# A change to a kernel

A Trainium2 kernel in raw Bass. Each change is traced through the code before it is run; then its result is given, and at the end why.

## The inputs

From the reference program:

~~~python
kernel_name = 'mk_decoder_postln_d1_seqx_r8_951b7f'
~~~

The reference program's inputs, by name, type and shape:

~~~text
x: float32 [32, 64, 256]
ctx_512: float32 [32, 64, 64]
L0_attn_Wq: float32 [256, 256]
L0_attn_Wk: float32 [256, 256]
L0_attn_Wv: float32 [256, 256]
L0_attn_Wg: float32 [256, 256]
L0_attn_Wp: float32 [256, 256]
L0_xattn_Wq: float32 [2048, 256]
L0_xattn_w_kc_q: float32 [16, 128, 192]
L0_xattn_w_kc_kv: float32 [16, 128, 64]
L0_xattn_W_qr: float32 [16, 192, 64]
L0_xattn_W_kr: float32 [16, 64, 64]
L0_xattn_Wo: float32 [256, 2048]
L0_ffn_gate_weight: float32 [32, 256]
L0_ffn_gate_up_proj: float32 [32, 192, 256]
L0_ffn_down_proj: float32 [32, 256, 96]
L0_ffn_layer_alpha: float32 []
~~~

## The kernel

This version passes the check below. Parts that the changes do not touch are left out, as marked.

~~~python
from contextlib import ExitStack
import numpy as np
import concourse.bass as bass
from concourse import mybir
F32 = mybir.dt.float32
F32R = mybir.dt.float32r
I32 = mybir.dt.int32
ALU = mybir.AluOpType
ACT = mybir.ActivationFunctionType
AX = mybir.AxisListType.X
P = 128
D = 256
KC = D // P
SEQ = 64
TOKENS = 32 * SEQ
TILES = 4
BT = TILES * P
BLOCKS = TOKENS // BT
SEQS = BT // SEQ
PAIRS = 8
DC = 64
DQ = 192
HALF = DQ // 2
EXPERTS = 32
# ... lines 25 to 27 left out
GROUP = 4
ROWS = GROUP * INTER // P
SHARE = INTER // ROWS
GROUPS = EXPERTS // GROUP
GW = GROUP * INTER
LN_EPS = 1e-5
RMS_EPS = float(np.finfo(np.float32).eps)
RSQRT_SEED = 1597463007.0
def build(nc, a, out, c_dram):
    ctx = ExitStack()
    sb = lambda stack, name, shape, dt=F32: stack.enter_context(nc.sbuf_tensor(name, shape, dt))
    sem = lambda name: ctx.enter_context(nc.semaphore(name))
    x2T_all = sb(ctx, "x2T_all", [P, KC, TOKENS])
    c_all = sb(ctx, "c_all", [P, BLOCKS * TILES, EXPERTS])
    ident = sb(ctx, "ident", [P, P])
    att = ExitStack()
    w_hi = sb(att, "w_hi", [P, 4, KC, D], F32R)
# ... lines 45 to 51 stand in the diff
    wp = sb(att, "wp", [P, KC, D])
    xb = sb(att, "xb", [P, TILES, D])
    xn = sb(att, "xn", [P, TILES, D])
    xT_hi = sb(att, "xT_hi", [P, KC, BT], F32R)
    xT_lo = sb(att, "xT_lo", [P, KC, BT], F32R)
    st = sb(att, "st", [P, BT])
# ... lines 58 to 69 stand in the diff
    rev_index = sb(att, "rev_index", [P, EXPERTS])
    alpha = sb(att, "alpha", [P, 1])
    small = sb(att, "small", [P, 160])
    stats = sb(att, "stats", [P, TILES, 6])
    rt = sb(att, "rt", [P, 4, TILES, EXPERTS])
    top = sb(att, "top", [P, TILES, TOPK])
    rs = sb(att, "rs", [P, 8, TILES])
# ... lines 77 to 83 left out
    qT, kT, gT = qkgv[:, 0:2], qkgv[:, 2:4], qkgv[:, 4:6]
    v = qkgv[:, 6:8].rearrange("p a (t d) -> p (a t) d", d=D)
    e = prod[:, 0:4, :].rearrange("p (k a) n -> p k (a n)", k=2)
    flat = roped[:, :, :, :].rearrange("p a b n -> p (a b n)")
# ... lines 88 to 100 stand in the diff
    f_hi = sb(ffn, "f_hi", [P, 2, KC * 2 * GW + ROWS * D], F32R)
    f_lo = sb(ffn, "f_lo", [P, 2, KC * 2 * GW + ROWS * D], F32R)
    cT = sb(ffn, "cT", [P, TOKENS])
    cb = sb(ffn, "cb", [P, 2, TOKENS])
    y_hi = sb(ffn, "y_hi", [P, KC, TOKENS], F32R)
    y_lo = sb(ffn, "y_lo", [P, KC, TOKENS], F32R)
    sg = sb(ffn, "sg", [P, 2, BT])
    su = sb(ffn, "su", [P, 2, BT])
    hc = sb(ffn, "hc", [P, 2, BT])
    h_hi = sb(ffn, "h_hi", [P, 3, BT], F32R)
    h_lo = sb(ffn, "h_lo", [P, 3, BT], F32R)
    res = sb(ffn, "res", [P, BLOCKS, TILES, D])
    fst = sb(ffn, "fst", [P, TILES, 6])
    fsm = sb(ffn, "fsm", [P, 24])
    fscale = sb(ffn, "fscale", [P, BLOCKS, 2, TILES])
# ... lines 116 to 122 left out
        return w[:, o:o + P]
    def down(w, j, m):
        o = GU + j * D + m * P
        return w[:, o:o + P]
# ... lines 127 to 133 stand in the diff
    s_const, s_raw1, s_raw2, s_raw3 = map(sem, ("const_loaded", "raw_a_loaded", "raw_m_loaded", "raw_u_loaded"))
    s_whi, s_wlo = sem("w_hi_ready"), sem("w_lo_ready")
    s_zero = sem("zeros_ready")
    s_aps, s_ahi, s_alo = sem("a_in_psum"), sem("a_hi_ready"), sem("a_lo_ready")
    s_mps, s_m = sem("m_in_psum"), sem("m_ready")
# ... lines 139 to 155 left out
    s_q, s_rp, s_rope = sem("q_big_in_psum"), sem("rope_products_ready"), sem("roped_ready")
    s_qr, s_lq = sem("latent_q_in_psum"), sem("latent_q_ready")
# ... lines 158 to 161 left out
    s_x2t, s_x2T = sem("x2T_in_psum"), sem("x2T_ready")
    s_lg = sem("logits_in_psum")
    s_lsub, s_lexp, s_c = sem("logits_shifted"), sem("logits_exp_ready"), sem("routing_ready")
# ... lines 165 to 178 left out
    class Own:
        def __init__(self, eng, s):
            self.eng, self.s, self.n = eng, s, 0
        def step(self, ins):
            ins.then_inc(self.s, 1)
# ... lines 184 to 191 left out
    def split_matmuls(pe, dst, l_hi, l_lo, r_hi, r_lo, first, last, check=False):
        pe.matmul(dst, l_hi, r_hi, start=first, stop=False, skip_group_check=check)
        pe.matmul(dst, l_hi, r_lo, start=False, stop=False, skip_group_check=check)
        return pe.matmul(dst, l_lo, r_hi, start=False, stop=last, skip_group_check=check)
# ... lines 196 to 218 left out
    C_BANKS = (6, 7, 5, 4)
    def turn_c(pe, n):
# ... lines 221 to 224 left out
        for t in range(TILES):
            src = rt[:, 3, t, :] if n == LAST else c_all[:, TILES * n + t, :]
            mm = pe.transpose(ps[0:EXPERTS, C_BANKS[n], t * P:(t + 1) * P], src, ident[:])
        mm.then_inc(s_ctp, 1)
    def cT_out(act, n):
        act.wait_ge(s_q, 24 * BLOCKS)
        act.wait_ge(s_ctp, n + 1)
        act.activation(cT[0:EXPERTS, cols(n)], ps[0:EXPERTS, C_BANKS[n], :], ACT.Copy).then_inc(s_cT, 1)
    def y_hi_out(act, n):
        src = x2T[:] if n == LAST else x2T_all[:, :, cols(n)]
        if n == LAST:
            act.wait_ge(s_x2T, 4 * BLOCKS)
# ... lines 237 to 239 left out
        act.activation(y_hi[:, :, cols(n)], src, ACT.Copy).then_inc(s_yhi, 1)
    def y_lo_out(pool, n):
        src = x2T[:] if n == LAST else x2T_all[:, :, cols(n)]
        pool.wait_ge(s_yhi, n + 1)
        pool.tensor_tensor(y_lo[:, :, cols(n)], src, y_hi[:, :, cols(n)].bitcast(F32), ALU.subtract).then_inc(s_ylo, 1)
    def f_hi_out(act, w, part):
        s = slice(part * 768, (part + 1) * 768)
        act.activation(f_hi[:, w, s], f_raw[:, w, s], ACT.Copy).then_inc(s_fhi, 1)
# ... lines 248 to 252 left out
    def f_lo_part(dve, w, g, part):
        dve.wait_ge(s_fhi, g * 3 + part // 2 + 1)
        s = slice(part * 384, (part + 1) * 384)
        ins = dve.tensor_tensor(f_lo[:, w, s], f_raw[:, w, s], f_hi[:, w, s].bitcast(F32), ALU.subtract)
        if part == F_PARTS - 1:
            ins.then_inc(s_flo, 1)
# ... lines 259 to 273 left out
    def ffn_scalar(act, x2T_out):
        def body(it, first, last):
            base = it * STEPS
            def hi(k):
# ... lines 278 to 280 left out
                act.activation(h_hi[:, k % 3], hc[:, k % 2], ACT.Copy).then_inc(s_hhi, 1)
            for k in range(STEPS):
# ... lines 283 to 285 left out
                act.activation(sg[:, k % 2], bank(2 * (k % 2)), ACT.Silu).then_inc(s_sg, 1)
# ... lines 287 to 291 left out
                if first and k == LOGITS_STEP:
                    act.wait_ge(s_lsub, BLOCKS)
# ... lines 294 to 325 left out
    def ffn_sync(sp, keep_x2):
# ... lines 327 to 329 left out
        def load_c(w, g, n):
            rows = c_dram[g, :, cols(n)].unsqueeze(1).broadcast_to((GROUP, SHARE, BT))
            sp.dma_start(cb[:, w, cols(n)], rows).then_inc(s_cb[w][n], 16)
        def store_c(n):
            sp.wait_ge(s_cT, n + 1)
            sp.dma_start(c_dram.rearrange("g e t -> (g e) t")[:, cols(n)], cT[0:EXPERTS, cols(n)]).then_inc(s_cdram, 16)
# ... lines 336 to 338 left out
        sp.wait_ge(s_qr, PAIRS * BLOCKS)
# ... lines 340 to 355 left out
        for n in range(BLOCKS):
            sp.wait_ge(s_res, TILES * (n + 1) - 2 * (n == LAST))
# ... lines 358 to 361 left out
    def ffn_vector(dve, own, shift_logits, route):
        dve.sem_inc(s_acc, 1)
        def final_norm(n, part):
# ... lines 365 to 370 left out
            else:
# ... lines 372 to 377 left out
                dve.scalar_tensor_tensor(out=fscale[:, n, 1], in0=fmv[:, :, 0], scalar=-1.0, in1=fscale[:, n, 0],
                                         op0=ALU.mult, op1=ALU.mult).then_inc(s_scale, 1)
                dve.wait_ge(s_scale, n + 1)
        def body(it, first, last):
# ... lines 382 to 384 left out
            def accumulate(nb):
# ... lines 386 to 390 left out
                dve.tensor_tensor(acc[:, :, cols(n)], acc[:, :, cols(n)], ps[:, 6:8, :], ALU.add).then_inc(s_acc, 1)
            for k in range(STEPS):
# ... lines 393 to 397 left out
                dve.tensor_tensor(su[:, k % 2], sg[:, k % 2], bank(2 * (k % 2) + 1), ALU.mult).then_inc(s_su, 1)
# ... lines 399 to 403 left out
                dve.tensor_tensor(hc[:, k % 2], su[:, k % 2], cb[:, w, cols(n)], ALU.mult).then_inc(s_hc, 1)
# ... lines 405 to 418 left out
            if last:
# ... lines 420 to 426 left out
                for t in (2, 3):
                    dve.tensor_scalar(res[:, LAST, t], y[:, t], fmv[:, t, 0:1], fscale[:, LAST, 0, t:t + 1],
                                      ALU.subtract, ALU.mult).then_inc(s_res_end, 1)
        over_groups(dve, body)
    def ffn_tensor(pe, turn_x2, logits):
        def body(it, first, last):
            base = it * STEPS
            def up(k):
# ... lines 435 to 447 left out
                for gu, s in ((0, s_g), (1, s_up)):
                    for kc in range(KC):
                        mm = split_matmuls(pe, bank(f + gu), gate_up(f_hi[:, w], kc, gu, j), gate_up(f_lo[:, w], kc, gu, j),
                                           y_hi[:, kc, cols(n)], y_lo[:, kc, cols(n)], kc == 0, kc == KC - 1)
                    mm.then_inc(s, 1)
            def dn(k):
                w, n, j = place(k)
                pe.wait_ge(s_hlo, base + k + 1)
                if first and k == 0:
                    pe.wait_ge(s_r2, 4 * BLOCKS)
                    pe.wait_ge(s_x2T, 4 * BLOCKS)
                if j == 0:
                    pe.wait_ge(s_acc, it * NB + k // ROWS + 1)
                for m in range(KC):
                    mm = split_matmuls(pe, bank(6 + m), down(f_hi[:, w], j, m), down(f_lo[:, w], j, m),
                                       h_hi[:, k % 3], h_lo[:, k % 3], j == 0, j == ROWS - 1)
                mm.then_inc(s_d, 1)
            def turn_out(n):
                pe.wait_ge(s_acc, GROUPS * BLOCKS - BLOCKS + n + 2)
                if n == 1:
                    pe.wait_ge(s_res, TILES)
# ... lines 469 to 471 left out
                for t in range(TILES):
                    for m in range(KC):
                        c = n * BT + t * P
                        mm = pe.transpose(ps[:, f + t // 2, (t % 2) * D + m * P:(t % 2) * D + (m + 1) * P],
                                          acc[:, m, c:c + P], ident[:])
                mm.then_inc(s_ft, 1)
            for k in range(STEPS):
# ... lines 479 to 481 left out
                if first and k == X2_STEP:
                    pe.wait_ge(s_x2T, 4 * BLOCKS - 2)
                    turn_x2(LAST, 2, 7)
                    pe.wait_ge(s_ct, 8 * BLOCKS)
                    turn_x2(LAST, 3, 5)
                if first and k == LOGITS_STEP:
                    logits(LAST, LAST_LOGITS)
# ... lines 489 to 501 left out
    LAST = BLOCKS - 1
# ... lines 503 to 512 left out
    def _(sp):
        def load_x(b):
            sp.dma_start(xb[:], a["x"][b]).then_inc(s_xb, 16)
        def load_kv(b):
            for h in range(2):
                sp.dma_start(kv[64 * h:64 * h + 64, :, :], a["ctx_512"][b]).then_inc(s_kv, 16)
        load_x(0)
# ... lines 520 to 534 stand in the diff
        sp.dma_start(raw_kcq, a["L0_xattn_w_kc_q"]).then_inc(s_raw1, 16)
        sp.dma_start(raw_wq, a["L0_xattn_Wq"]).then_inc(s_raw1, 16)
        sp.wait_ge(s_wlo, 4)
        sp.dma_start(raw_kv, a["L0_xattn_w_kc_kv"]).then_inc(s_raw3, 16)
# ... lines 539 to 545 stand in the diff
            sp.dma_start(x2T_all[:, :, bass.ts(b, BT)], x2T[:]).then_inc(s_kept, 16)
        def keep_c(b):
            sp.wait_ge(s_c, b + 1)
            sp.dma_start(c_all[:, bass.ts(b, TILES), :], rt[:, 3, :, :]).then_inc(s_kept, 16)
# ... lines 550 to 560 left out
            keep_c(b)
        next_kv(LAST - 1)
        keep_x2(LAST - 1)
        keep_c(LAST - 1)
# ... lines 565 to 574 stand in the diff
            for lo, src in ((0, 32), (32, 0)):
                sink = ropek[:, 1, lo:lo + 32].unsqueeze(1).broadcast_to((P, SEQS, 32))
                pool.tensor_tensor(kt[:, :, lo:lo + 32], kv[:, :, src:src + 32], sink, ALU.mult).then_inc(s_kprod, 1)
            pool.wait_ge(s_kprod, 3 * b + 2)
            pool.tensor_tensor(kv[:], kv[:], cosk, ALU.mult).then_inc(s_kprod, 1)
        def diagonal(b):
            pool.wait_ge(s_kprod, 3 * b + 3)
            for h in range(2):
                r = slice(64 * h, 64 * h + 64)
# ... lines 584 to 587 left out
        def linear(b):
            rope_kv(b)
            diagonal(b)
        def pairs(b, later, following):
# ... lines 592 to 598 stand in the diff
                    pool.tensor_tensor(roped[:, p % 2, k], prod[:, 2 * k], prod[:, 2 * k + 1], ALU.add)\
                        .then_inc(s_rope, 1)
        def cross(b, following):
            if following:
# ... lines 603 to 613 left out
    def _(act):
        def squares(b):
            act.wait_ge(s_xb, 16 * b + 16)
            for t in range(TILES):
                act.activation(xn[:, t], xb[:, t], ACT.Square, accum_out=ss[:, t:t + 1]).then_inc(s_ss, 1)
        def xT_hi_out(b, m, s_in, s_done):
            act.wait_ge(s_in, 2 * b + m + 1)
            act.activation(xT_hi[:, m], bank((6, 7)[m]), ACT.Copy).then_inc(s_done, 1)
        def tanh(b, i):
            act.wait_ge(s_pj, 8 * b + i + 1)
            act.activation(qkgv[:, (0, 1, 2, 3, 6, 7, 4, 5)[i]], bank(6 + i % 2), ACT.Tanh, scale=0.5).then_inc(s_th, 1)
        def x2T_out(b, t, f):
            act.wait_ge(s_x2t, 4 * b + t + 1)
            if t == 0:
                act.wait_ge(s_kept, 32 * b + 1)
            act.activation(x2T[:, :, t * P:(t + 1) * P],
                           ps[:, f, 0:KC * P].rearrange("p (c s) -> p c s", c=KC), ACT.Copy).then_inc(s_x2T, 1)
        def bdT_out(b, i):
            act.wait_ge(s_bdt, 2 * b + i + 1)
            act.activation(bdT[:, 4 * i:4 * i + 4, :].rearrange("p s n -> p (s n)"), bank(KV_BANKS[i]), ACT.Copy)\
                .then_inc(s_bdT, 1)
        def a_hi_out(k):
            p, kc = k // KC, k % KC
            act.wait_ge(s_aps, k + 1)
            act.activation(a_hi[:, kc, p, :], ps[:, k % 4, 0:384], ACT.Copy).then_inc(s_ahi, 1)
        def linear(b):
            squares(b)
            def w_hi_out(i):
                act.wait_ge(s_raw0[i], 16)
                act.activation(w_hi[:, i], raw_w[i], ACT.Copy).then_inc(s_whi, 1)
            w_hi_out(0)
            xT_hi_out(b, 0, s_xt, s_xthi)
            xT_hi_out(b, 1, s_xt, s_xthi)
            for i in range(1, 4):
# ... lines 648 to 656 stand in the diff
                a_hi_out(k)
            tanh(b, 6)
            tanh(b, 7)
            for k in range(4, 16):
                a_hi_out(k)
            for i in range(PAIRS // 2):
                act.wait_ge(s_ups, i + 1)
                act.activation(u_w[:, 2 * i:2 * i + 2, :], bank(4 + i % 2).rearrange("p (r d) -> p r d", d=D), ACT.Copy)\
                    .then_inc(s_u, 1)
            xT_hi_out(b, 0, s_x1t, s_x1hi)
            xT_hi_out(b, 1, s_x1t, s_x1hi)
            bdT_out(b, 0)
            bdT_out(b, 1)
# ... lines 670 to 684 stand in the diff
                    act.wait_ge(s_x1c, b + 1)
                    squares(b + 1)
        def cross(b, following):
# ... lines 688 to 693 left out
            def turned(t):
                act.wait_ge(s_tp, 4 * b + t + 1)
                act.activation(at[:, t % 2], ps[:, 2:4, :].rearrange("p k (r s) -> p (k r) s", s=P), ACT.Copy)\
                    .then_inc(s_at, 1)
            def context(t):
                for h in range(2):
                    act.wait_ge(s_av, 8 * b + 2 * t + h + 1)
                    act.activation(ct[:, :, 64 * h:64 * h + 64], bank(4 + h).rearrange("p (r s) -> p r s", s=SEQ),
                                   ACT.Copy).then_inc(s_ct, 1)
            xout = lambda t: x2T_out(b, t, 5 if following else 7)
# ... lines 704 to 759 left out
    def _(dve):
# ... lines 761 to 778 left out
        def rms(b):
# ... lines 780 to 784 left out
            for t in range(TILES):
                dve.tensor_scalar(xn[:, t], xb[:, t], nt[:, 1, t:t + 1], None, ALU.mult).then_inc(s_xn, 1)
        def xT_lo_out(b, m, s_in, s_done):
            dve.wait_ge(s_in, 2 * b + m + 1)
            dve.tensor_tensor(xT_lo[:, m], bank(6 + m), xT_hi[:, m].bitcast(F32), ALU.subtract).then_inc(s_done, 1)
        def silu(b, i):
            dve.wait_ge(s_th, 8 * b + i + 1)
            dst = qkgv[:, (0, 1, 2, 3, 6, 7)[i]]
            dve.scalar_tensor_tensor(out=dst, in0=dst, scalar=1.0, in1=bank(6 + i % 2), op0=ALU.add, op1=ALU.mult)\
                .then_inc(s_pa, 1)
        def masked(b):
            dve.wait_ge(s_st, b + 1)
            dve.tensor_tensor(st[:].rearrange("p (t n) -> p t n", n=P), bank(6).rearrange("p (t n) -> p t n", n=P),
                              mask[:].unsqueeze(1).broadcast_to((P, TILES, P)), ALU.mult).then_inc(s_sm, 1)
        def gated(b, m):
            dve.wait_ge(s_ot, 2 * b + m + 1)
            dve.scalar_tensor_tensor(out=gT[:, m], in0=gT[:, m], scalar=1.0, in1=bank((7, 6)[m]),
                                     op0=ALU.add, op1=ALU.mult).then_inc(s_og, 1)
        def residual1(b, i):
            dve.wait_ge(s_y, 2 * b + i + 1)
            dve.scalar_tensor_tensor(
                out=xn[:, 2 * i:2 * i + 2], in0=bank(7 - i).rearrange("p (t n) -> p t n", n=D), scalar=1.0 / 16,
                in1=xb[:, 2 * i:2 * i + 2], op0=ALU.mult, op1=ALU.add).then_inc(s_r1, 1)
        def norm1(b):
            dve.wait_ge(s_r1, 2 * b + 2)
            own.need()
            norm_rows(xn, 0, TILES, s_x1)
        def a_lo_out(k):
            p, kc = k // KC, k % KC
            dve.wait_ge(s_ahi, k + 1)
            dve.tensor_tensor(a_lo[:, kc, p, :], ps[:, k % 4, 0:384], a_hi[:, kc, p, :].bitcast(F32), ALU.subtract)\
                .then_inc(s_alo, 1)
        def linear(b):
            rms(b)
            def w_lo_out(i):
                dve.wait_ge(s_whi, i + 1)
                dve.tensor_tensor(w_lo[:, i], raw_w[i], w_hi[:, i].bitcast(F32), ALU.subtract).then_inc(s_wlo, 1)
# ... lines 822 to 841 left out
            xT_lo_out(b, 0, s_x1hi, s_x1lo)
            xT_lo_out(b, 1, s_x1hi, s_x1lo)
            dve.wait_ge(s_tables, 4 * 16)
# ... lines 845 to 854 stand in the diff
                if following and p == 6:
# ... lines 856 to 884 stand in the diff
                dve.wait_ge(s_sc, 8 * b + 2 * t + i + 1)
                sc = heads(bank(i))
                m = mx[:, t % 2, 8 * i:8 * i + 8]
# ... lines 888 to 890 left out
                dve.tensor_tensor(heads(e[:, t % 2, i * 512:(i + 1) * 512]), sc, bc(m, SEQ), ALU.subtract)\
                    .then_inc(s_sub, 1)
        def normalise(b, t, halves=(0, 1)):
            for i in halves:
# ... lines 895 to 901 left out
                dve.tensor_tensor(w, w, bc(sm[:, 1, 8 * i:8 * i + 8], SEQ), ALU.mult).then_inc(s_nrm, 1)
        def residual2(b, t, f):
# ... lines 904 to 906 left out
            dve.tensor_tensor(x1[:, t], ps[:, f, 0:D], x1[:, t], ALU.add).then_inc(s_r2, 1)
        def norm2(b, t):
            dve.wait_ge(s_r2, 4 * b + t + 1)
            own.need()
            norm_rows(x1, t, 1, s_x2)
        r0, r1, r2, r3 = (rt[:, k] for k in range(4))
        row = lambda k: rs[:, k, :]
        rb = lambda k: bc(row(k), EXPERTS)
# ... lines 915 to 920 left out
        def shift_logits(b, place):
# ... lines 922 to 925 left out
            dve.tensor_tensor(r0, lg, rb(0), ALU.subtract).then_inc(s_lsub, 1)
        def route(b, part):
# ... lines 928 to 970 left out
            else:
# ... lines 972 to 978 left out
                dve.tensor_tensor(r3, r2, rb(2), ALU.mult).then_inc(s_c, 1)
# ... lines 980 to 1034 left out
    def _(pe):
        def turn_x(b, m, s_in, s_done):
            for t in range(TILES):
                pe.wait_ge(s_in, 4 * b + t + 1)
                mm = pe.transpose(ps[:, 6 + m, t * P:(t + 1) * P], xn[:, t, m * P:(m + 1) * P], ident[:])
            mm.then_inc(s_done, 1)
        def projection(b, i):
# ... lines 1042 to 1046 left out
            if w == 2:
                for t in (2 * m, 2 * m + 1):
                    s = slice(t * P, (t + 1) * P)
                    for kc in range(KC):
                        mm = split_matmuls(pe, ps[:, 6 + m, (t % 2) * D:(t % 2 + 1) * D], xT_hi[:, kc, s],
                                           xT_lo[:, kc, s], w_hi[:, w, kc, :], w_lo[:, w, kc, :],
                                           kc == 0, kc == KC - 1)
            else:
                s = slice(m * P, (m + 1) * P)
                for kc in range(KC):
                    mm = split_matmuls(pe, bank(6 + m), w_hi[:, w, kc, s], w_lo[:, w, kc, s], xT_hi[:, kc, :],
                                       xT_lo[:, kc, :], kc == 0, kc == KC - 1)
            mm.then_inc(s_pj, 1)
        def self_scores(b):
            pe.wait_ge(s_th, 8 * b + 7)
            for t in range(TILES):
                s = slice(t * P, (t + 1) * P)
                for kc in range(KC):
                    mm = pe.matmul(ps[:, 6, s], kT[:, kc, s], qT[:, kc, s], start=kc == 0, stop=kc == KC - 1)
            mm.then_inc(s_st, 1)
        def self_context(b, m):
# ... lines 1068 to 1071 left out
            for t in range(TILES):
                s = slice(t * P, (t + 1) * P)
                mm = pe.matmul(ps[:, 7 - m, s], v[:, t, m * P:(m + 1) * P], st[:, s], start=True, stop=True)
            mm.then_inc(s_ot, 1)
        def attn_out(b, i):
            pe.wait_ge(s_og, 2 * b + 2)
            for t in (2 * i, 2 * i + 1):
                for kc in range(KC):
                    mm = pe.matmul(ps[:, 7 - i, (t % 2) * D:(t % 2 + 1) * D], gT[:, kc, t * P:(t + 1) * P],
                                   wp[:, kc, :], start=kc == 0, stop=kc == KC - 1)
            mm.then_inc(s_y, 1)
        def turn_kv(b, i, f):
            pe.wait_ge(s_bd, 2 * b + 2)
            for q in range(4 * i, 4 * i + 4):
# ... lines 1086 to 1098 stand in the diff
            for k in range(k0, k1):
                p, kc = k // KC, k % KC
                if k >= 4:
# ... lines 1102 to 1114 stand in the diff
            for i in range(PAIRS // 2):
                if i >= 2:
                    pe.wait_ge(s_u, i - 1)
                for p in (2 * i, 2 * i + 1):
                    for h in range(2):
                        mm = pe.matmul(ps[64 * h:64 * h + 64, 4 + i % 2, (p % 2) * D:(p % 2 + 1) * D],
                                       raw_kv[:, 2 * p + h, :], raw_wo[:, 2 * p + h, :], start=True, stop=True)
                mm.then_inc(s_ups, 1)
        def turn_x2(b, t, f):
            pe.wait_ge(s_x2, 4 * b + t + 1)
            for m in range(KC):
                mm = pe.transpose(ps[:, f, m * P:(m + 1) * P], x1[:, t, m * P:(m + 1) * P], ident[:])
            mm.then_inc(s_x2t, 1)
        def logits(b, place):
            pe.wait_ge(s_x2T, 4 * b + 4)
            for t in range(TILES):
                for kc in range(KC):
                    mm = pe.matmul(place[:, t * EXPERTS:(t + 1) * EXPERTS], x2T[:, kc, t * P:(t + 1) * P],
                                   gate_w[:, kc, :], start=kc == 0, stop=kc == KC - 1)
            mm.then_inc(s_lg, 1)
        def linear(b):
# ... lines 1136 to 1160 left out
            pe.wait_ge(s_u, PAIRS // 2)
            pe.wait_ge(s_alo, PAIRS * KC)
            turn_kv(b, 0, KV_BANKS[0])
            turn_kv(b, 1, KV_BANKS[1])
            pe.wait_ge(s_tables, 4 * 16)
            pe.sem_inc(s_kept, 1)
        def pairs(b, later, following):
# ... lines 1168 to 1206 stand in the diff
            def scores(t):
                pe.wait_ge(s_rp, 24 * b + 24)
                for p in range(PAIRS):
                    if t >= 1 and p % 4 == 0:
                        pe.wait_ge(s_sub, 8 * b + 2 * t - 1 + p // 4)
                    if t == 0:
                        pe.wait_ge(s_lq, 8 * b + p + 1)
                    for h in range(2):
                        mm = pe.matmul(ps[64 * h:64 * h + 64, p // 4, (p % 4) * P:(p % 4 + 1) * P],
                                       lq[:, p, t * P + 64 * h:t * P + 64 * h + 64], bdT[:, 2 * t + h, :],
                                       start=True, stop=True)
                    if p % 4 == 3:
                        mm.then_inc(s_sc, 1)
            def turn(t):
                for p in range(PAIRS):
                    if p % 4 == 0:
                        pe.wait_ge(s_nrm, 8 * b + 2 * t + p // 4 + 1)
                    mm = pe.transpose(ps[:, 2 + p // 4, (p % 4) * P:(p % 4 + 1) * P], e[:, t % 2, p * P:(p + 1) * P],
                                      ident[:])
                mm.then_inc(s_tp, 1)
            def context(t):
# ... lines 1228 to 1232 left out
                for h in range(2):
                    if following and t == 3 and h == 1:
                        pe.wait_ge(s_x2T, 4 * b + 2)
                    if not following and t >= 1:
                        pe.wait_ge(s_ct, 8 * b + 2 * t)
                    pe.matmul(bank(4 + h), bd[:, 2 * t + h, :], at[:, t % 2, :, 64 * h:64 * h + 64],
                              start=True, stop=True).then_inc(s_av, 1)
            def project(t):
# ... lines 1241 to 1244 left out
                for p in range(PAIRS):
                    mm = pe.matmul(ps[:, f, 0:D], ct[:, p, :], u_w[:, p, :], start=p == 0, stop=p == PAIRS - 1)
                mm.then_inc(s_uo, 1)
            def xout(t):
                if following:
                    pe.wait_ge(s_ct, 8 * b + 6)
                if t >= 1:
                    pe.wait_ge(s_x2T, 4 * b + t)
                turn_x2(b, t, 5 if following else 7)
            if following:
                pe.wait_ge(s_lq, 8 * b + 7)
                turn_x(n, 0, s_xn, s_xt)
                pe.wait_ge(s_lq, 8 * b + 8)
# ... lines 1258 to 1296 left out
            else:
                pe.wait_ge(s_lq, 8 * b + 7)
                turn_c(pe, 0)
                pe.wait_ge(s_lq, 8 * b + 8)
                turn_c(pe, 1)
                pe.wait_ge(s_rp, 24 * b + 24)
# ... lines 1303 to 1322 left out
        ffn_tensor(pe, turn_x2, logits)
    ctx.close()
def _constants():
    f = np.float32
    c = {"ident": np.eye(P, dtype=f)}
    j, i = np.arange(P)[:, None], np.arange(P)[None, :]
    c["mask"] = ((j // SEQ == i // SEQ) & (j <= i)).astype(f)
    def table(dim):
        inv = (f(1.0) / np.power(f(10000.0), np.arange(0, dim, 2, dtype=f) / f(dim))).astype(f)
# ... lines 1332 to 1343 stand in the diff
    c["rev_index"] = np.tile(np.arange(EXPERTS, 0, -1, dtype=f)[None], (P, 1))
    return c
def kernel(**inputs):
    import concourse.bacc as bacc
# ... lines 1348 to 1363 stand in the diff
                            .transpose(0, 1, 3, 2, 4).reshape(GROUPS, P, ROWS * D),
        "L0_ffn_layer_alpha": x["L0_ffn_layer_alpha"].reshape(1, 1),
        **_constants(),
    }
    nc = bacc.Bacc("TRN2", target_bir_lowering=False, num_devices=1)
    arrays = {n: np.ascontiguousarray(v) for n, v in lay.items()}
    aps = {n: nc.dram_tensor("in_" + n, v.shape, mybir.dt.from_np(v.dtype), kind="ExternalInput").ap()
           for n, v in arrays.items()}
    out = nc.dram_tensor("out", (BLOCKS, P, TILES, D), F32, kind="ExternalOutput").ap()
    c_dram = nc.dram_tensor("routing", (GROUPS, GROUP, TOKENS), F32).ap()
    build(nc, aps, out, c_dram)
    got = run(nc, [{"in_" + n: v for n, v in arrays.items()}], core_ids=[0]).results[0]["out"]
    return np.ascontiguousarray(got.transpose(0, 2, 1, 3)).reshape(32, SEQ, D)
~~~

## The check

Each version is built for the chip and then run in the instruction-level simulator with its race detector on. The run must end, and the outputs must be finite and agree with the reference within bounds. A version can fail by a data race, a semaphore race, a deadlock, NaN or inf, wrong values, a read of memory that it has not written, or a refusal by the build. The simulator fills memory that was never written with NaN and refuses most reads of bytes that still belong to an earlier tile.

## Change 1, to the kernel above

~~~diff
--- before.py
+++ after.py
@@ -45,7 +45,7 @@
     w_lo = sb(att, "w_lo", [P, 4, KC, D], F32R)
     a_hi = sb(att, "a_hi", [P, KC, PAIRS, 3 * P], F32R)
     a_lo = sb(att, "a_lo", [P, KC, PAIRS, 3 * P], F32R)
-    m_w = sb(att, "m_w", [P, PAIRS, 3 * P])
+    m_w = sb(att, "m_w", [P, PAIRS, 4 * DC])
     ropeq = sb(att, "ropeq", [P, 6, SEQ])
     ropek = sb(att, "ropek", [P, 2, DC])
     mask = sb(att, "mask", [P, P])
@@ -58,12 +58,12 @@
     qkgv = sb(att, "qkgv", [P, PAIRS, BT])
     lq = sb(att, "lq", [P, PAIRS, BT])
     u_w = sb(att, "u_w", [P, PAIRS, D])
-    roped = sb(att, "roped", [P, 2, 3, BT])
+    roped = sb(att, "roped", [P, 2, 4, BT])
     kv = sb(att, "kv", [P, SEQS, DC])
     kt = sb(att, "kt", [P, SEQS, DC])
     bd = sb(att, "bd", [P, SEQS, P])
     bdT = sb(att, "bdT", [P, SEQS, P])
-    prod = sb(att, "prod", [P, 6, BT])
+    prod = sb(att, "prod", [P, 4, BT])
     x1 = sb(att, "x1", [P, TILES, D])
     x2T = sb(att, "x2T", [P, KC, BT])
     gate_w = sb(att, "gate_w", [P, KC, EXPERTS])
@@ -88,13 +88,14 @@
     at = flat[:, 0:2048].rearrange("p (k r s) -> p k r s", k=2, s=P)
     ct = flat[:, 2048:3072].rearrange("p (r s) -> p r s", s=P)
     raw_wq = lq[:, :, :].rearrange("p r n -> p (r n)").rearrange("p (h c) -> p h c", h=16)
-    raw_kcq = flat.rearrange("p (h q) -> p h q", h=16)
+    raw_kcq = flat[:, 0:3072].rearrange("p (h q) -> p h q", h=16)
     x2f = x2T_all[:, :, :].rearrange("p c n -> p (c n)")
-    l_qr = x2f[:, 0:3072].rearrange("p (r t n) -> p r t n", r=PAIRS, t=3)
-    r_kr = x2f[:, 3072:4096].rearrange("p (r n) -> p r n", r=PAIRS)
+    l_qr = x2f[:, 0:2048].rearrange("p (r k n) -> p r k n", r=PAIRS, k=4)
+    r_kr = x2f[:, 2048:2560].rearrange("p (r n) -> p r n", r=PAIRS)
     raw_wo = x2f.rearrange("p (h n) -> p h n", h=16)
     raw_kv = prod[:, 0:2, :].rearrange("p a n -> p (a n)").rearrange("p (h d) -> p h d", h=16)
-    raw_w = [prod[:, i, :].rearrange("p (c n) -> p c n", n=D) for i in range(2, 6)]
+    raw_w = [w.rearrange("p (c n) -> p c n", n=D)
+             for w in (prod[:, 2, :], prod[:, 3, :], roped[:, 1, 2, :], roped[:, 1, 3, :])]
     att.close()
     ffn = ExitStack()
     f_raw = sb(ffn, "f_raw", [P, 2, KC * 2 * GW + ROWS * D])
@@ -127,7 +128,9 @@
     ps = ctx.enter_context(nc.psum_tensor("ps", [P, 8, 512], F32))
     bank = lambda i: ps[:, i, :]
     KV_BANKS = (3, 5)
-    LOGITS = ps[:, 7, KC * P:KC * P + TILES * EXPERTS]
+    LOGITS = ps[:, 5, 0:TILES * EXPERTS]
+    m_bank = lambda g, h: 4 + (g + h) % 2
+    q_bank = lambda p, h: (6 if p < PAIRS - 1 else 2, 7)[h]
     LAST_LOGITS = ps[:, 4, 0:TILES * EXPERTS]
     s_ident, s_tables = sem("ident_loaded"), sem("tables_loaded")
     s_raw0 = [sem(f"raw_w{c}_loaded") for c in "qkvg"]
@@ -520,15 +523,8 @@
         sp.dma_start(ident[:], a["ident"]).then_inc(s_ident, 16)
         for i, name in enumerate(("L0_attn_Wq", "L0_attn_Wk", "L0_attn_Wv", "L0_attn_Wg")):
             sp.dma_start(raw_w[i], a[name]).then_inc(s_raw0[i], 16)
-        qr, kr = a["L0_xattn_W_qr"], a["L0_xattn_W_kr"]
-        sp.wait_ge(s_zero, 1)
-        for dst, src in (
-            (l_qr[0:64, :, 0, 0:96], qr[:, :, 0, 0:96]), (l_qr[0:64, :, 1, 0:96], qr[:, :, 0, 96:192]),
-            (l_qr[64:128, :, 0, 96:128], qr[:, :, 1, 0:32]), (l_qr[64:128, :, 1, 96:128], qr[:, :, 1, 96:128]),
-            (l_qr[64:128, :, 2, 0:64], qr[:, :, 1, 32:96]), (l_qr[64:128, :, 2, 64:128], qr[:, :, 1, 128:192]),
-            (r_kr[0:64, :, 0:64], kr[:, :, 0, :]), (r_kr[64:128, :, 64:128], kr[:, :, 1, :]),
-        ):
-            sp.dma_start(dst, src).then_inc(s_raw2, 16)
+        sp.dma_start(x2f[:, 0:2048], a["L0_xattn_W_qr"]).then_inc(s_raw2, 16)
+        sp.dma_start(x2f[:, 2048:2560], a["L0_xattn_W_kr"]).then_inc(s_raw2, 16)
         for dst, name in ((mask[:], "mask"), (ropek[:], "ropek"), (wp[:], "L0_attn_Wp")):
             sp.dma_start(dst, a[name]).then_inc(s_const, 16)
         load_kv(0)
@@ -539,7 +535,7 @@
         for dst, name in ((ropeq[:], "ropeq"), (rev_index[:], "rev_index"), (gate_w[:], "L0_ffn_gate_weight")):
             sp.dma_start(dst, a[name]).then_inc(s_tables, 16)
         sp.dma_start(alpha[:], a["L0_ffn_layer_alpha"].broadcast_to((P, 1))).then_inc(s_tables, 16)
-        sp.wait_ge(s_mps, PAIRS)
+        sp.wait_ge(s_mps, PAIRS // 2)
         sp.dma_start(raw_wo, a["L0_xattn_Wo"]).then_inc(s_raw3, 16)
         def keep_x2(b):
             sp.wait_ge(s_x2T, 4 * b + 4)
@@ -565,10 +561,9 @@
         ffn_sync(sp, keep_x2)
     @block.gpsimd
     def _(pool):
-        pool.memset(x2f, 0.0).then_inc(s_zero, 1)
         pool.memset(bd[:, :, :], 0.0).then_inc(s_zero, 1)
         pool.wait_ge(s_const, 3 * 16)
-        pool.wait_ge(s_zero, 2)
+        pool.wait_ge(s_zero, 1)
         cosk = ropek[:, 0, :].unsqueeze(1).broadcast_to((P, SEQS, DC))
         def rope_kv(b):
             pool.wait_ge(s_kv, 32 * b + 32)
@@ -592,7 +587,7 @@
             if later:
                 pool.wait_ge(s_uo, 4 * b)
             for p in range(PAIRS):
-                for k in range(3):
+                for k in range(2):
                     pool.wait_ge(s_rp, 24 * b + 3 * p + k + 1)
                     if p >= 2 and k == 0:
                         pool.wait_ge(s_qr, 8 * b + p - 1)
@@ -648,9 +643,12 @@
                 w_hi_out(i)
             tanh(b, 0)
             tanh(b, 1)
-            for p in range(PAIRS):
-                act.wait_ge(s_mps, p + 1)
-                act.activation(m_w[:, p, :], ps[:, 4 + p % 2, 0:384], ACT.Copy).then_inc(s_m, 1)
+            for g in range(PAIRS // 2):
+                act.wait_ge(s_mps, g + 1)
+                for h in range(2):
+                    act.activation(m_w[64 * h:64 * h + 64, 2 * g:2 * g + 2, :],
+                                   ps[64 * h:64 * h + 64, m_bank(g, h), :].rearrange("p (r n) -> p r n", r=2),
+                                   ACT.Copy).then_inc(s_m, 1)
             for i in range(2, 6):
                 tanh(b, i)
             for k in range(4):
@@ -670,15 +668,21 @@
         def pairs(b, later, following):
             act.wait_ge(s_x1, 4 * b + 4)
             if later:
-                x2T_out(b - 1, 2, 6)
+                x2T_out(b - 1, 2, 5)
             else:
                 act.activation(x1[:], xn[:], ACT.Copy).then_inc(s_x1c, 1)
             for p in range(PAIRS):
                 act.wait_ge(s_qr, 8 * b + p + 1)
-                act.activation(lq[:, p], bank(6 + p % 2), ACT.Copy).then_inc(s_lq, 1)
+                for h in range(2):
+                    for th in range(2):
+                        r = 64 * (h ^ th)
+                        ins = act.activation(lq[64 * h:64 * h + 64, p, 256 * th:256 * th + 256],
+                                             ps[r:r + 64, q_bank(p, h), 0:256], ACT.Copy)
+                ins.then_inc(s_lq, 1)
                 if later and p == 0:
-                    x2T_out(b - 1, 3, 7)
+                    x2T_out(b - 1, 3, 2)
                     act.activation(x1[:], xn[:], ACT.Copy).then_inc(s_x1c, 1)
+                if later and p == 2:
                     act.wait_ge(s_lsub, b)
                     act.activation(rt[:, 1], rt[:, 0], ACT.Exp).then_inc(s_lexp, 1)
                 if following and p == 1:
@@ -845,10 +849,9 @@
             own.step(dve.tensor_scalar(neg, alpha[:], 0.0, None, ALU.is_lt))
             own.restart()
         t64 = lambda ap: ap.rearrange("p (s n) -> p s n", n=SEQ)
-        def times(dst, src, table, r=slice(0, P), o=slice(0, P)):
+        def times(dst, src, table):
             return dve.tensor_tensor(
-                t64(prod[o, dst, :]), t64(ps[r, src, :]),
-                ropeq[r, table, :].unsqueeze(1).broadcast_to((r.stop - r.start, SEQS, SEQ)), ALU.mult)
+                t64(dst), t64(bank(src)), ropeq[:, table, :].unsqueeze(1).broadcast_to((P, SEQS, SEQ)), ALU.mult)
         def pairs(b, later, following):
             own.need()
             for p in range(PAIRS):
@@ -856,29 +859,30 @@
                     rms(b + 1)
                 f = 3 * (p % 2)
                 for k in range(3):
-                    if p >= 1:
-                        dve.wait_ge(s_rope, 24 * b + 3 * p - 2 + k)
                     if k < 2:
+                        if p >= 1:
+                            dve.wait_ge(s_rope, 16 * b + 2 * p - 1 + k)
                         dve.wait_ge(s_q, 24 * b + 3 * p + 2)
-                        times(2 * k, f + k, 2 * k)
-                        times(2 * k + 1, f + 1 - k, 2 * k + 1).then_inc(s_rp, 1)
+                        times(prod[:, 2 * k], f + k, 2 * k)
+                        times(prod[:, 2 * k + 1], f + 1 - k, 2 * k + 1).then_inc(s_rp, 1)
                     else:
+                        if p >= 2:
+                            dve.wait_ge(s_qr, 8 * b + p - 1)
                         dve.wait_ge(s_q, 24 * b + 3 * p + 3)
-                        times(4, f + 2, 4)
-                        times(5, f + 2, 5, slice(64, 128), slice(0, 64))
-                        times(5, f + 2, 5, slice(0, 64), slice(64, 128)).then_inc(s_rp, 1)
+                        times(roped[:, p % 2, 2], f + 2, 4)
+                        times(roped[:, p % 2, 3], f + 2, 5).then_inc(s_rp, 1)
                 if later and p == 0:
                     norm2(b - 1, 3)
-                if later and p == 1:
+                if later and p == 2:
                     shift_logits(b - 1, LOGITS)
-                if later and 2 <= p < 5:
-                    route(b - 1, 2 * p - 4)
-                    route(b - 1, 2 * p - 3)
+                if later and 3 <= p < 6:
+                    route(b - 1, 2 * p - 6)
+                    route(b - 1, 2 * p - 5)
             own.restart()
         heads = lambda ap: ap.rearrange("p (h l) -> p h l", l=SEQ)
         def shift(b, t):
             if t == 0:
-                dve.wait_ge(s_rope, 24 * b + 24)
+                dve.wait_ge(s_rope, 16 * b + 16)
             if t >= 2:
                 dve.wait_ge(s_tp, 4 * b + t - 1)
             for i in range(2):
@@ -1086,13 +1090,17 @@
                 mm = pe.transpose(ps[:, f, (q % 4) * P:(q % 4 + 1) * P], bd[:, q, :], ident[:])
             mm.then_inc(s_bdt, 1)
         def fold_m():
-            pe.wait_ge(s_raw2, 8 * 16)
-            for p in range(PAIRS):
-                if p >= 2:
-                    pe.wait_ge(s_m, p - 1)
-                for t in range(3):
-                    mm = pe.matmul(ps[:, 4 + p % 2, t * P:(t + 1) * P], l_qr[:, p, t, :], r_kr[:, p, :],
-                                   start=True, stop=True)
+            pe.wait_ge(s_raw2, 2 * 16)
+            for g in range(PAIRS // 2):
+                if g >= 2:
+                    pe.wait_ge(s_m, 2 * g - 2)
+                for p in (2 * g, 2 * g + 1):
+                    for k in range(4):
+                        for h in range(2):
+                            r = slice(64 * h, 64 * h + 64)
+                            o = (p % 2 * 4 + k) * DC
+                            mm = pe.matmul(ps[r, m_bank(g, h), o:o + DC], l_qr[r, p, k, :], r_kr[r, p, :],
+                                           start=True, stop=True)
                 mm.then_inc(s_mps, 1)
         def fold_a(k0, k1):
             pe.wait_ge(s_raw1, 32)
@@ -1102,13 +1110,11 @@
                     pe.wait_ge(s_alo, k - 3)
                 o = ps[:, k % 4, 0:384]
                 l = [raw_wq[:, 2 * p + h, kc * P:(kc + 1) * P] for h in range(2)]
-                w0 = raw_kcq[:, 2 * p, :].rearrange("p (g q) -> p g q", g=2)
-                w1 = raw_kcq[:, 2 * p + 1, :].rearrange("p (g q) -> p g q", g=2)
-                ab = o[:, 0:256].rearrange("p (g q) -> p g q", g=2)
-                pe.matmul(ab[:, :, 0:96], l[0], w0, start=True, stop=True)
-                pe.matmul(ab[:, :, 96:128], l[1], w1[:, :, 0:32], start=True, stop=True)
-                pe.matmul(o[:, 256:384].rearrange("p (g q) -> p g q", g=2), l[1], w1[:, :, 32:96],
-                          start=True, stop=True).then_inc(s_aps, 1)
+                for h in range(2):
+                    mm = pe.matmul(o.rearrange("p (k n) -> p k n", k=3)[:, :, 64 * h:64 * h + 64], l[h],
+                                   raw_kcq[:, 2 * p + h, :].rearrange("p (k n) -> p k n", k=3),
+                                   start=True, stop=True)
+                mm.then_inc(s_aps, 1)
         def fold_u():
             pe.wait_ge(s_raw3, 32)
             pe.wait_ge(s_m, PAIRS)
@@ -1168,39 +1174,48 @@
             def latent_q(p):
                 if p == 0:
                     pe.wait_ge(s_bdT, 2 * b + 2)
-                if p == 0 and later:
-                    pe.wait_ge(s_x2T, 4 * b - 1)
-                if p == 1 and later:
-                    pe.wait_ge(s_lsub, b)
-                if p >= 2:
-                    pe.wait_ge(s_lq, 8 * b + p - 1)
-                for k in range(3):
-                    pe.wait_ge(s_rope, 24 * b + 3 * p + k + 1)
-                    mm = pe.matmul(bank(6 + p % 2), m_w[:, p, k * P:(k + 1) * P], roped[:, p % 2, k, :],
-                                   start=k == 0, stop=k == 2)
+                if p >= 1:
+                    pe.wait_ge(s_lq, 8 * b + p)
+                for k in range(4):
+                    if k < 2:
+                        pe.wait_ge(s_rope, 16 * b + 2 * p + k + 1)
+                    elif k == 2:
+                        pe.wait_ge(s_rp, 24 * b + 3 * p + 3)
+                    if k < 3:
+                        pe.nop(nofuse=True)
+                    for h in range(2):
+                        for th in range(2):
+                            i = slice(64 * h, 64 * h + 64)
+                            r = 64 * (h ^ th)
+                            mm = pe.matmul(ps[r:r + 64, q_bank(p, h), 0:256], m_w[i, p, k * DC:(k + 1) * DC],
+                                           roped[i, p % 2, k, 256 * th:256 * th + 256], start=k == 0, stop=k == 3)
                 mm.then_inc(s_qr, 1)
             pe.wait_ge(s_x1lo, 2 * b + 2)
             for p in range(PAIRS):
                 if p == 1:
                     pe.wait_ge(s_bdT, 2 * b + 2)
                 if later and p == 1:
-                    turn_x2(b - 1, 2, 6)
+                    turn_x2(b - 1, 2, 5)
                     pe.wait_ge(s_r2, 4 * b)
                     pe.wait_ge(s_ct, 8 * b)
                 if p >= 2:
                     pe.wait_ge(s_rp, 24 * b + 3 * p - 3)
+                if later and p == 2:
+                    turn_x2(b - 1, 3, 2)
+                if later and p == 3:
+                    logits(b - 1, LOGITS)
                 for k in range(3):
+                    if later and k == 2 and p in (1, 2):
+                        pe.wait_ge(s_x2T, 4 * b - 2 + p)
+                    if later and k == 2 and p == 3:
+                        pe.wait_ge(s_lsub, b)
                     s = slice(k * P, (k + 1) * P)
                     for kc in range(KC):
                         mm = split_matmuls(pe, bank(3 * (p % 2) + k), a_hi[:, kc, p, s], a_lo[:, kc, p, s],
                                            xT_hi[:, kc, :], xT_lo[:, kc, :], kc == 0, kc == KC - 1)
                     mm.then_inc(s_q, 1)
-                if later and p == 2:
-                    logits(b - 1, LOGITS)
                 if p >= 1:
                     latent_q(p - 1)
-                if later and p == 1:
-                    turn_x2(b - 1, 3, 7)
             latent_q(PAIRS - 1)
         def cross(b, following):
             n = b + 1
@@ -1332,12 +1347,11 @@
         ang = np.repeat(np.arange(SEQ, dtype=f)[:, None] * inv[None, :], 2, axis=1)
         return np.sin(ang).astype(f), np.cos(ang).astype(f)
     sin, cos = table(DQ)
-    up = np.r_[0:96, 0:32]
-    cu = np.r_[32:96]
-    c["ropeq"] = np.ascontiguousarray(np.stack([
-        cos[:, up].T, -sin[:, up].T, cos[:, up + HALF].T, sin[:, up + HALF].T,
-        np.concatenate([cos[:, cu], cos[:, cu + HALF]], 1).T,
-        np.concatenate([sin[:, cu + HALF], -sin[:, cu]], 1).T], axis=1)).astype(f)
+    low, high = np.arange(0, 64), np.arange(64, 96)
+    rows = np.stack([cos[:, low], -sin[:, low], cos[:, low + HALF], sin[:, low + HALF],
+                     np.concatenate([cos[:, high], cos[:, high + HALF]], 1),
+                     np.concatenate([sin[:, high + HALF], -sin[:, high]], 1)])
+    c["ropeq"] = np.ascontiguousarray(np.tile(rows.transpose(2, 0, 1), (2, 1, 1))).astype(f)
     sin, cos = table(DC)
     sin = np.concatenate([-sin[:, :32], sin[:, 32:]], 1)
     c["ropek"] = np.ascontiguousarray(np.tile(np.stack([cos, sin], axis=1), (2, 1, 1))).astype(f)
@@ -1348,16 +1362,18 @@
     from concourse.bass_utils import run_bass_kernel_spmd as run
     x = {k: np.asarray(v) for k, v in inputs.items()}
     tiles = lambda w: w.reshape(-1, P, w.shape[-1]).transpose(1, 0, 2)
+    order = np.r_[0:64, 96:160, 64:96, 160:192, 160:192, 64:96]
     lay = {
         "x": x["x"].reshape(BLOCKS, TILES, P, D).transpose(0, 2, 1, 3),
         "ctx_512": x["ctx_512"].reshape(BLOCKS, SEQS, SEQ, DC).transpose(0, 2, 1, 3),
         **{n: tiles(x[n].T) for n in ("L0_attn_Wq", "L0_attn_Wk", "L0_attn_Wv", "L0_attn_Wg", "L0_attn_Wp",
                                       "L0_ffn_gate_weight", "L0_xattn_Wo")},
         "L0_xattn_Wq": tiles(x["L0_xattn_Wq"]),
-        "L0_xattn_w_kc_q": x["L0_xattn_w_kc_q"].transpose(1, 0, 2),
+        "L0_xattn_w_kc_q": x["L0_xattn_w_kc_q"][:, :, order[0:DQ]].transpose(1, 0, 2),
         "L0_xattn_w_kc_kv": x["L0_xattn_w_kc_kv"].transpose(1, 0, 2),
-        "L0_xattn_W_qr": x["L0_xattn_W_qr"].reshape(PAIRS, 2, DQ, 64).transpose(3, 0, 1, 2),
-        "L0_xattn_W_kr": x["L0_xattn_W_kr"].reshape(PAIRS, 2, DC, 64).transpose(3, 0, 1, 2),
+        "L0_xattn_W_qr": x["L0_xattn_W_qr"][:, order].reshape(PAIRS, 2, 4 * 64, 64).transpose(1, 3, 0, 2)
+                         .reshape(P, PAIRS * 4 * 64),
+        "L0_xattn_W_kr": x["L0_xattn_W_kr"].reshape(PAIRS, 2, DC, 64).transpose(1, 3, 0, 2).reshape(P, PAIRS * DC),
         "L0_ffn_gate_up_proj": x["L0_ffn_gate_up_proj"].reshape(GROUPS, GROUP, 2, ROWS, SHARE, KC, P)
                                .transpose(0, 6, 5, 2, 3, 1, 4).reshape(GROUPS, P, KC * 2 * GW),
         "L0_ffn_down_proj": x["L0_ffn_down_proj"].transpose(0, 2, 1).reshape(GROUPS, GROUP, ROWS, SHARE, D)
~~~

### Trace

1. The hunks in order:
 - `m_w` goes from 384 to 256 columns per pair.
 - `roped` becomes `[P,2,4,BT]` and `prod` drops to 4 rows. `raw_kcq`, `l_qr`, `r_kr` and `raw_w` are re-aliased.
 - `LOGITS` moves from bank 7 to bank 5. `m_bank` and `q_bank` are new.
 - SP replaces eight padded loads with two, and the raw_wo gate becomes `s_mps` 4. Pool loses the x2f memset.
 - Pool adds only k=0,1. ACT copies m in four half-pairs of instructions and lq in four pieces. x2T tiles 2 and 3 go through banks 5 and 2, and Exp moves to p=2.
 - DVE writes the third product pair straight into `roped[.., 2]` and `[.., 3]`, and `s_rope` counts 16 per block. Shift and route move one pair later.
 - PE: `fold_m`, `fold_a` and `latent_q` are rewritten, and x2 turns and logits are moved.
 - Host: rope tables, column order and W_qr/W_kr layouts.

2. Aliases. `flat` has 2·4·512 = 4096 floats. `raw_kcq` takes 0:3072 (16·192). `raw_w[2]` and `raw_w[3]` take 3072:3584 and 3584:4096, and `raw_w[0:2]` take prod rows 2 and 3, while `raw_kv` takes rows 0 and 1. Nothing overlaps. `l_qr` is 8·4·64 = 2048 floats and `r_kr` is 512. The two loads fill exactly these, so the zero fill has no reader left in `fold_m`. `wait_ge(s_raw2, 2*16)` needs both full counts. `raw_wo` overwrites x2f only after `s_mps` 4, the last fold group.

3. Arithmetic. Chunk 0 holds dims 0:64, chunk 1 holds 96:160, chunk 2 holds 64:96 and 160:192. `roped0` = f·cos(low) − (f+1)·sin(low). `roped1` = (f+1)·cos + f·sin. Chunk 2 times table 4 meets W_qr order 64:96,160:192. Chunk 2 times table 5 gives q[64+j]·sin, which belongs to output 160+j, and −q[160+j]·sin, which belongs to 64+j. The W_qr order for k=3 is 160:192,64:96, so it matches. `order` has 256 entries. `np.tile` gives [128,6,64], the shape of `ropeq`. W_qr transposes to (h, j, pair, q), which puts head h at partitions 64h. The column index needs a three-dimensional input.

4. `fold_m`. Group 0 writes rows 0:64 of bank 4 and rows 64:128 of bank 5; group 1 uses the opposite halves; group 2 returns to group 0's places after `s_m` 2, and group 3 after 4. ACT gives two increments per group, 8 in all, which meets `fold_u`'s `wait_ge(s_m, PAIRS)`. Can group 1 collide with ACT's copy of group 0? ACT may read bank 4 rows 0:64 while PE writes bank 4 rows 64:128. The Trainium skill (PSUM) puts a conflict at bank × 32-partition quadrant, and measured different quadrants of one bank as clean. The two row tiles of one group write different banks. At a group change, row tiles 64 and 0 follow each other into one bank in disjoint quadrants; the measured error is for the same quadrant, though the quoted guide is stricter. This remains a small risk.

5. `latent_q`. Row tile h=0 writes `q_bank` 6 (bank 2 for p=7) and h=1 writes bank 7, so the row tiles use different banks. For h=0, th 0/1 gives rows 0:64 and 64:128; for h=1 the halves swap, and ACT reads the same `r = 64*(h^th)`. `start` at k=0 clears the bank only in the two written quadrants, so four open accumulations keep separate bits. The final matmul carries `s_qr`, and matmuls complete in program order. Reuse: `s_lq` 8b+p says the copy of p−1 has ended. At p=0 banks 6 and 7 are last read by `xT_lo_out`, closed by `s_x1lo`.

6. Bank 2 at p=7: q(6) used banks 0 to 2. `latent_q(6)` already waited `s_rp` 24b+21, so the DVE has read it. Later `turn(0)` writes bank 2 behind `scores(0)`, which waits `s_lq` 8b+8. The next block's `turn_x` into bank 6 waits only 8b+7, and the p=7 copy does not use bank 6. Bank 7 waits 8b+8. `turn_c` has the same pair of waits.

7. Rope counts. Pool does 2 per pair. At DVE p=1 the waits are 16b+1 and 16b+2; at p=7 they are 16b+13 and 16b+14; these are the adds of p−1. `latent_q(7)` waits 16b+15 and 16b+16, then `s_rp` 24b+24. `s_rp` still gets 3 per pair, so Pool's thresholds hold. The direct write to `roped[p%2,2]` at p≥2 waits `s_qr` 8b+p−1, which is `latent_q(p-2)`. Pool waits likewise.

8. Does the p=0 DVE write hit `at` (flat 0:2048) of the previous block? It waits `s_q` 24b+3, from a PE matmul after all of the previous `cross`, and PE completes in order. `roped[1,2:4]` lies outside `at` and `ct`. In block 0 the raw weights there were read before `s_wlo` 4, and `raw_kcq` before `s_aps` 16, which the DVE's a_lo work has consumed.

9. Bank 5 at p=1: `turn_x2(b-1,2,5)` now stands ahead of `wait_ge(s_ct, 8*b)`. Can context(3) still be in ACT's hands in bank 5? `project(3)` on the same queue reads the whole ct, so it must follow those copies; its wait lines are left out, and no project call stands in `pairs`. bdT's use of bank 5 is closed by `s_bdT` 2b+2. The project bank is not printed; KV_BANKS = (3,5) leaves 4 free for it, and q(1) into bank 4 comes after `s_r2`. q(1) k=2 waits `s_x2T` 4b−1, after ACT reads tile 2.

10. p=2: bank 2 was freed by `s_rp` 24b+3, tile 3 is turned, and q(2) k=2 waits `s_x2T` 4b. p=3: bank 5 was freed by `s_rp` 24b+6, logits are written, and q(3) k=2 waits `s_lsub` b.

11. Deadlock check for b=1. ACT x2T tile 2 lets q(1) finish, `latent_q(0)` runs, ACT copies lq(0) and then waits tile 3. PE turns it at p=2 after norm2(0,3), which the DVE does at the end of p=0. At p=3 PE does logits before waiting; the DVE reaches `shift_logits` after its p=2 products, which need `s_q` 33 and `s_qr` 9, both given. ACT's Exp follows lq(2), which needs `latent_q(2)` after q(3) k=2; the DVE's shift precedes that, and route starts at p=3 and needs no later PE work than that. Route still covers parts 0 to 5. No cycle.

12. Addresses shift under the FFN overlay: buffers between `ropeq` and `u_w` start 1024 floats lower. In floats after `ident`, cb is 15872:19968 and now also covers mask, wp and part of xb; its load waits `s_qr` 32. y_hi is 19968:24064, over xb, xn, xT and part of st; y_hi's own wait lines 237-239 are left out, but xT was under it before too. sg at 28160:29184 now meets lq (28288:32384), and h_hi slot 2 meets u_w (32384:34432). Both are written from FFN matmul results, which PE issues after scores and project. res meets roped much later. Total space shrinks by 4 KiB.

13. Operands: 64-row slices start at 0 or 64, outputs are fp32, and ACT shifts partitions by 64 between PSUM and lq. The nop only holds PE's queue behind the wait and signals nothing.

14. No fault follows from the printed lines. The riskiest new access is the write of tile 2 into bank 5, closed by `s_bdT` and by PE having passed `project(3)`; next is the half-bank sharing in `fold_m`, closed by the quadrant rule. The forecast is a pass.

Verdict before the run: it passes the check (chance of passing: 81 in 100).

### Result

The version passed the check. It also gave the right result on a Trainium2 chip.

## Why change 1 passed

A near version failed with a data race:

~~~text
PsumBankConflict: PSUM bank conflict (core 0): PE WRITE(ps) and the earlier Activation READ(ps) both use PSUM bank 6, partitions 0-31, and nothing orders them: the earlier instruction is Activation instruction #52 and engine PE is only synchronized with Activation instructions through #50.
Prior Instruction I-636 : ACT Activation wait:S[latent_q_in_psum]>=1 out=[dt.float32@lq_set:[[4096, 64], [1, 256]]] in=[dt.float32@ps_set+3072:[[4096, 64], [1, 256]], 0, 1, 0] func=ActivationFunctionType.Copy 
[cut]
~~~

From that version to this one (the hunks that bear on the fault; 6 others are left out):

~~~diff
--- before.py
+++ after.py
@@ -129,8 +129,7 @@
     bank = lambda i: ps[:, i, :]
     KV_BANKS = (3, 5)
+    LOGITS = ps[:, 5, 0:TILES * EXPERTS]
     m_bank = lambda g, h: 4 + (g + h) % 2
     q_bank = lambda p, h: (6 if p < PAIRS - 1 else 2, 7)[h]
-    q_cols = lambda p: slice(p % 2 * 256, p % 2 * 256 + 256)
-    LOGITS = ps[:, 7, KC * P:KC * P + TILES * EXPERTS]
     LAST_LOGITS = ps[:, 4, 0:TILES * EXPERTS]
     s_ident, s_tables = sem("ident_loaded"), sem("tables_loaded")
@@ -679,9 +678,10 @@
                         r = 64 * (h ^ th)
                         ins = act.activation(lq[64 * h:64 * h + 64, p, 256 * th:256 * th + 256],
-                                             ps[r:r + 64, q_bank(p, h), q_cols(p)], ACT.Copy)
+                                             ps[r:r + 64, q_bank(p, h), 0:256], ACT.Copy)
                 ins.then_inc(s_lq, 1)
                 if later and p == 0:
-                    x2T_out(b - 1, 3, 6, 256)
+                    x2T_out(b - 1, 3, 2)
                     act.activation(x1[:], xn[:], ACT.Copy).then_inc(s_x1c, 1)
+                if later and p == 2:
                     act.wait_ge(s_lsub, b)
                     act.activation(rt[:, 1], rt[:, 0], ACT.Exp).then_inc(s_lexp, 1)
@@ -1175,10 +1175,6 @@
                 if p == 0:
                     pe.wait_ge(s_bdT, 2 * b + 2)
-                if p == 0 and later:
-                    pe.wait_ge(s_x2T, 4 * b - 1)
-                if p == 1 and later:
-                    pe.wait_ge(s_lsub, b)
-                if p >= 2:
-                    pe.wait_ge(s_lq, 8 * b + p - 1)
+                if p >= 1:
+                    pe.wait_ge(s_lq, 8 * b + p)
                 for k in range(4):
                     if k < 2:
@@ -1186,10 +1182,11 @@
                     elif k == 2:
                         pe.wait_ge(s_rp, 24 * b + 3 * p + 3)
-                    pe.nop(nofuse=True)
+                    if k < 3:
+                        pe.nop(nofuse=True)
                     for h in range(2):
                         for th in range(2):
                             i = slice(64 * h, 64 * h + 64)
                             r = 64 * (h ^ th)
-                            mm = pe.matmul(ps[r:r + 64, q_bank(p, h), q_cols(p)], m_w[i, p, k * DC:(k + 1) * DC],
+                            mm = pe.matmul(ps[r:r + 64, q_bank(p, h), 0:256], m_w[i, p, k * DC:(k + 1) * DC],
                                            roped[i, p % 2, k, 256 * th:256 * th + 256], start=k == 0, stop=k == 3)
                 mm.then_inc(s_qr, 1)
~~~

The easiest break was the latent q accumulation in banks 6 and 7. In all pairs before the last, `q_bank` gives the same two banks, so `latent_q(p)` writes where ACT may still be copying pair p-1. What keeps it right is `if p >= 1:` with `pe.wait_ge(s_lq, 8 * b + p)`: the copy of p-1 has ended before the first matmul of p.

The near version put alternate pairs in different columns through `q_cols(p)`. It waited only `if p >= 2:` for `8 * b + p - 1`, which is the copy of p-2. At b=0, p=1 it had no `s_lq` wait.

The message names ACT #52, waiting `latent_q_in_psum>=1` and reading from `ps_set+3072`, which is 6·512, the start of bank 6. That is the h=0, th=0 copy of pair 0. PE was ordered only through #50. The PE write is likely `latent_q(1)`, since the message does not name it. Disjoint columns did not help.

The deciding rule stands in the Trainium skill's PSUM page and agrees with the message: PE and ACT may not touch the same bank and 32-partition quadrant at once, whatever the columns.

The trace in hindsight. The forecast was right, and step 5 decided it: "`s_lq` 8b+p says the copy of p−1 has ended". Step 9 leaned on left-out project waits and guessed its bank from KV_BANKS; step 12 leaned on left-out FFN waits; step 13's purpose for the nop is a guess. The simulator run settles that its race detector accepts the overlay and the bank 5 turn. The chip's right result shows no harm from the half-bank sharing in `fold_m`, which step 4 left as a small risk, though one result does not prove every timing.

To carry over. When a change packs successive pairs into different columns of one PSUM bank, in the same quadrants, and ACT copies each pair by itself, check that the PE write still waits for the ACT copy of the immediately preceding pair, because the limit is bank and quadrant, not columns.
